# Input-projection weight loads and release of the attention-score PSUM bank in the fused decoder layer (per-slot load semaphores, new owner of the bank release)

A Trainium2 kernel in raw Bass, reviewed for correctness before it was run.

## The reference

~~~python
import numpy as np
import jax
import jax.numpy as jnp
def _softmax(x, axis=-1):
    return jax.nn.softmax(x, axis=axis)
def _gelu(x):
    return jax.nn.gelu(x, approximate=True)
def _silu(x):
    return jax.nn.silu(x)
def _sigmoid(x):
    return jax.nn.sigmoid(x)
def _layernorm(x, axis=-1, eps=1e-05):
    m = jnp.mean(x, axis=axis, keepdims=True)
    v = jnp.var(x, axis=axis, keepdims=True)
    return (x - m) / jnp.sqrt(v + eps)
def _scatter_add(tgt, idx, src, axis=0):
    return tgt.at[idx].add(src)
def _segment_sum(src, seg, n):
    return jax.ops.segment_sum(src, seg, n)
kernel_name = 'mk_decoder_postln_d1_seqx_r4_b1d858'
def setup_inputs(seed: int=0):
    np.random.seed(seed)
    _w = jnp.asarray
    def _rec_inputs():
        import jax
        import jax.numpy as jnp
        _rk = jax.random.key(seed)
        x = 7.22e-05 + 1 * jax.random.normal(jax.random.fold_in(_rk, 1), (4, 512, 512), jnp.float32)
        _lenS = 512 - jax.random.randint(jax.random.fold_in(_rk, 7), (4,), 0, max(1, 512 // 4) + 1, jnp.int32)
        _lenS2 = 512 - jax.random.randint(jax.random.fold_in(_rk, 8), (4,), 0, max(1, 512 // 4) + 1, jnp.int32)
        _ctx_1024P = jax.random.normal(jax.random.fold_in(_rk, 11), (4, 16, 256), jnp.float32)
        _ctx_1024c = jax.random.dirichlet(jax.random.fold_in(_rk, 511), 0.3 * jnp.ones((16,), jnp.float32), (4, 512))
        _ctx_1024t = jnp.einsum('bsk,bkd->bsd', _ctx_1024c, _ctx_1024P)
        _ctx_1024t = _ctx_1024t * jax.lax.rsqrt(jnp.mean(jnp.square(_ctx_1024t)) + 1e-12) * 0.953939
        ctx_1024 = 2.81802e-05 + 1.00001 * (_ctx_1024t + 0.3 * jax.random.normal(jax.random.fold_in(_rk, 611), (4, 512, 256), jnp.float32))
        return (x, ctx_1024)
    x, ctx_1024 = _rec_inputs()
    def _L0_attn_setup():
        import jax, jax.numpy as jnp
        import numpy as np
        from jax import lax
        B, L, H = (2, 256, 512)
        E, N, TR, K = (1024, 16, 128, 4)
        key = jax.random.key(seed)
        ks = jax.random.split(key, 10)
        s = lambda d: 1.0 / np.sqrt(d)
        return {'input_states': jax.random.normal(ks[0], (B, L, H), jnp.float32), 'W_in': jax.random.normal(ks[1], (H, 2 * E), jnp.float32) * s(H), 'conv_kernel': jax.random.normal(ks[2], (E, 1, K), jnp.float32) * s(K), 'conv_bias': jax.random.normal(ks[3], (E,), jnp.float32) * 0.01, 'W_x': jax.random.normal(ks[4], (E, TR + 2 * N), jnp.float32) * s(E), 'W_dt': jax.random.normal(ks[5], (TR, E), jnp.float32) * s(TR), 'b_dt': jax.random.normal(ks[6], (E,), jnp.float32) * 0.01, 'W_out': jax.random.normal(ks[7], (E, H), jnp.float32) * s(E), 'A_log': jax.random.uniform(ks[8], (E, N), jnp.float32, 0.0, 2.0), 'D': jax.random.normal(ks[9], (E,), jnp.float32)}
    _L0_attn_all = _L0_attn_setup()
    _L0_attn_in = {k: v for k, v in _L0_attn_all.items() if k in ('W_in', 'conv_kernel', 'conv_bias', 'W_x', 'W_dt', 'b_dt', 'W_out', 'A_log', 'D')}
    del _L0_attn_all
    def _L0_xattn_setup():
        import jax, jax.numpy as jnp
        import numpy as np
        key = jax.random.key(seed)
        ks = jax.random.split(key, 6)
        B, L, N, C, D = (8, 128, 512, 256, 128)
        return {'teacher_logits': jax.random.normal(ks[0], (B, L, N), dtype=jnp.float32), 'teacher_features': jax.random.normal(ks[1], (B, N, C), dtype=jnp.float32), 'Wq': jax.random.normal(ks[2], (D, C), dtype=jnp.float32) * (1.0 / np.sqrt(C)), 'bq': jnp.zeros((D,), dtype=jnp.float32), 'Wk': jax.random.normal(ks[3], (D, C), dtype=jnp.float32) * (1.0 / np.sqrt(C)), 'bk': jnp.zeros((D,), dtype=jnp.float32)}
    _L0_xattn_all = _L0_xattn_setup()
    _L0_xattn_in = {k: v for k, v in _L0_xattn_all.items() if k in ('Wq', 'bq', 'Wk', 'bk')}
    del _L0_xattn_all
    def _L0_ffn_setup():
        import jax, jax.numpy as jnp
        import numpy as np
        QMAX = 127.0
        QMIN = -128.0
        key = jax.random.key(seed)
        k1, k2, k3 = jax.random.split(key, 3)
        B, N, D, O = (4, 1024, 512, 512)
        x = jax.random.normal(k1, (B, N, D), dtype=jnp.float32)
        weight = jax.random.normal(k2, (O, D), dtype=jnp.float32)
        bias = jax.random.normal(k3, (O,), dtype=jnp.float32)
        return {'x': x, 'weight': weight, 'bias': bias}
    _L0_ffn_all = _L0_ffn_setup()
    _L0_ffn_in = {k: v for k, v in _L0_ffn_all.items() if k in ('weight', 'bias')}
    del _L0_ffn_all
    return {'x': x, 'ctx_1024': ctx_1024, 'L0_attn_W_in': _L0_attn_in['W_in'], 'L0_attn_conv_kernel': _L0_attn_in['conv_kernel'], 'L0_attn_conv_bias': _L0_attn_in['conv_bias'], 'L0_attn_W_x': _L0_attn_in['W_x'], 'L0_attn_W_dt': _L0_attn_in['W_dt'], 'L0_attn_b_dt': _L0_attn_in['b_dt'], 'L0_attn_W_out': _L0_attn_in['W_out'], 'L0_attn_A_log': _L0_attn_in['A_log'], 'L0_attn_D': _L0_attn_in['D'], 'L0_xattn_Wq': _L0_xattn_in['Wq'], 'L0_xattn_bq': _L0_xattn_in['bq'], 'L0_xattn_Wk': _L0_xattn_in['Wk'], 'L0_xattn_bk': _L0_xattn_in['bk'], 'L0_ffn_weight': _L0_ffn_in['weight'], 'L0_ffn_bias': _L0_ffn_in['bias']}
def reference(x, ctx_1024, L0_attn_W_in, L0_attn_conv_kernel, L0_attn_conv_bias, L0_attn_W_x, L0_attn_W_dt, L0_attn_b_dt, L0_attn_W_out, L0_attn_A_log, L0_attn_D, L0_xattn_Wq, L0_xattn_bq, L0_xattn_Wk, L0_xattn_bk, L0_ffn_weight, L0_ffn_bias):
    import jax
    import jax.numpy as jnp
    def _L0_attn_ref(input_states, W_in, conv_kernel, conv_bias, W_x, W_dt, b_dt, W_out, A_log, D):
        import jax, jax.numpy as jnp
        import numpy as np
        from jax import lax
        B, L, H = (2, 256, 512)
        E, N, TR, K = (1024, 16, 128, 4)
        b, l, _ = input_states.shape
        dtype = input_states.dtype
        proj = jnp.einsum('blh,he->bel', input_states, W_in)
        hidden, gate = jnp.split(proj, 2, axis=1)
        x = lax.conv_general_dilated(hidden, conv_kernel, window_strides=(1,), padding=((K - 1, K - 1),), feature_group_count=E)[..., :l]
        hidden = jax.nn.silu(x + conv_bias[None, :, None])
        hs_ble = hidden.transpose(0, 2, 1)
        ssm_p = jnp.einsum('ble,ed->bld', hs_ble, W_x)
        dt, Bm, Cm = jnp.split(ssm_p, [TR, TR + N], axis=-1)
        dts = jax.nn.softplus(jnp.einsum('blr,re->ble', dt, W_dt) + b_dt)
        A = -jnp.exp(A_log.astype(jnp.float32))
        dA = jnp.exp(dts[..., None] * A[None, None])
        dBu = dts[..., None] * Bm[:, :, None, :] * hs_ble[..., None]
        def step(state, inp):
            a, bu, c = inp
            state = a * state + bu
            y = jnp.einsum('ben,bn->be', state.astype(dtype), c)
            return (state, y)
        init = jnp.zeros((b, E, N), dtype=dtype)
        _, ys = lax.scan(step, init, (dA.transpose(1, 0, 2, 3), dBu.transpose(1, 0, 2, 3), Cm.transpose(1, 0, 2)))
        scan_out = ys.transpose(1, 2, 0)
        y = (scan_out + hidden * D[None, :, None]) * jax.nn.silu(gate)
        return jnp.einsum('bel,eh->blh', y, W_out)
    def _L0_xattn_ref(teacher_logits, teacher_features, Wq, bq, Wk, bk):
        import jax, jax.numpy as jnp
        import numpy as np
        query = jnp.einsum('bnc,dc->bnd', teacher_features, Wq) + bq
        key = jnp.einsum('bnc,dc->bnd', teacher_features, Wk) + bk
        energy = jnp.einsum('bnd,bmd->bnm', query, key)
        attention = jax.nn.softmax(energy, axis=-1)
        x_m = jnp.einsum('bln,bmn->blm', teacher_logits, attention)
        return x_m
    def _L0_ffn_ref(x, weight, bias):
        import jax, jax.numpy as jnp
        import numpy as np
        QMAX = 127.0
        QMIN = -128.0
        w_max = jnp.clip(jnp.max(jnp.abs(weight), axis=1, keepdims=True), 1e-08, None)
        w_scale = w_max / QMAX
        w_q = jnp.clip(jnp.round(weight / w_scale), QMIN, QMAX).astype(jnp.int8)
        w_scale = w_scale.squeeze(1).astype(jnp.float32)
        x_max = jnp.max(jnp.abs(x), axis=2, keepdims=True)
        x_scale = jnp.maximum(x_max / QMAX, 1e-12)
        x_q = jnp.clip(jnp.round(x / x_scale), QMIN, QMAX).astype(jnp.int8)
        acc = jnp.einsum('bnd,od->bno', x_q.astype(jnp.int32), w_q.astype(jnp.int32))
        y = acc.astype(jnp.float32) * x_scale.astype(jnp.float32) * w_scale[None, None, :]
        y = y + bias
        return y.astype(x.dtype)
    x = _layernorm(x + _L0_attn_ref(x, L0_attn_W_in, L0_attn_conv_kernel, L0_attn_conv_bias, L0_attn_W_x, L0_attn_W_dt, L0_attn_b_dt, L0_attn_W_out, L0_attn_A_log, L0_attn_D), axis=-1)
    x = _layernorm(x + _L0_xattn_ref(x, ctx_1024, L0_xattn_Wq, L0_xattn_bq, L0_xattn_Wk, L0_xattn_bk), axis=-1)
    x = _layernorm(x + _L0_ffn_ref(x, L0_ffn_weight, L0_ffn_bias), axis=-1)
    return x
_drawn_inputs = setup_inputs
def setup_inputs(seed=0):
    import zlib
    import numpy as np
    out = dict(_drawn_inputs(seed))
    spreads = {'L0_xattn_bq': (0.0, 0.1), 'L0_xattn_bk': (0.0, 2.0)}
    factors = {'L0_attn_conv_bias': 6.081, 'L0_attn_b_dt': 24.012}
    for name, (base, spread) in spreads.items():
        noise = np.random.default_rng([zlib.crc32(name.encode()), seed]).standard_normal(out[name].shape)
        drawn = base * np.exp(spread * noise) if base else spread * noise
        out[name] = jnp.asarray(drawn.astype(out[name].dtype))
    for name, factor in factors.items():
        out[name] = (out[name] * factor).astype(out[name].dtype)
    return out
~~~

## The kernel before

This version failed with a semaphore race:

~~~text
SemaphoreRace: PE (I-5623) waits for semaphore $105 w_in_tile_loaded >= 16, which can be met by SP (I-52) (incremented it to 16) and also by SP (I-57) (incremented it to 48): on hardware the wait may pass after either.
~~~

~~~python
from contextlib import ExitStack
import concourse.bass as bass
from concourse import mybir
ALU = mybir.AluOpType
ACT = mybir.ActivationFunctionType
F32 = mybir.dt.float32
BF16 = mybir.dt.bfloat16
AX_X = mybir.AxisListType.X
P = 128
NB = 4
T = 512
H = 512
KH = H // P
E = 1024
NE = E // P
N = 16
TR = 128
KC = 4
CT = 256
NQ = 4
NJ = N // 4
UNITS = NE * NQ
TT = T // P
RING = 6
QMAX = 127.0
ROUND = 12582912.0
EPS = 1e-5
def items(b, g):
    keys = []
    before, after = 0 <= b - 1, b + 1 < NB
    n = NE * b + g // 4
    if before and g in WO_AT:
        keys.append(("wo", b - 1, WO_AT.index(g)))
    if before and g in ATTN_AT:
        keys += [(kind, b - 1, i) for kind, i in ATTN_AT[g]]
    if after and 8 <= g < 8 + 2 * NE and g % 2 == 0:
        keys.append(("h", b + 1, (g - 8) // 2))
    if before:
        for kind, first in (("xt", 14), ("av", 15), ("qt", 19), ("ff", 20)):
            if g >= first and (g - first) % 2 == 0 and (g - first) // 2 < TT:
                keys.append((kind, b - 1, (g - first) // 2))
    if after and g == 24:
        keys.append(("dt", b + 1, 0))
    if after and g == 25:
        keys.append(("bc", b + 1, 0))
    if g % 4 == 1 and 0 <= n - 1 < NB * NE:
        keys.append(("g", (n - 1) // NE, (n - 1) % NE))
    if g % 4 == 3 and 0 <= n + 2 < NB * NE:
        keys.append(("z", (n + 2) // NE, (n + 2) % NE))
    if b == -1 and g in (28, 29):
        keys += [("w", 0, 2 * (g - 28)), ("w", 0, 2 * (g - 28) + 1)]
    if b == -1 and g == 30:
        keys.append(("ws", 0, 0))
    return keys
WO_AT = [3, 4, 6, 7]
ATTN_AT = {8: [("q", 0), ("k", 0)], 9: [("en", 0), ("en", 1)], 11: [("at", 0), ("en", 2)],
           12: [("at", 1), ("en", 3)], 13: [("at", 2)], 14: [("at", 3)]}
STEPS = [(b, g) for b in range(-1, NB + 1) for g in range(UNITS)]
def norm_order():
    return [key for b, g in STEPS for key in items(b, g) if key[0] in ("wo", "av", "ff")]
def decoder_layer(nc, x, xT, ctxT, w_in, conv_k, conv_b, w_x, w_dt, b_dt, w_out, a_log, d_skip,
                  wqT, bq, wkT, bk, ffn_w, ffn_b, out):
    order = [key for b, g in STEPS for key in items(b, g)]
    turn = {key: (n % 2, n // 2) for n, key in enumerate(order)}
    temp = {key: m for m, key in enumerate(k for k in order if k[0] in "hzg")}
    wuse = [key for key in order if key[0] in "hg"]
    norm = {key: n for n, key in enumerate(norm_order())}
    bc_dram = nc.dram_tensor("bc_rows", [NB, 2 * N, T], F32).ap()
    with ExitStack() as ctx:
        def sb(name, shape, dt=F32):
            return ctx.enter_context(nc.sbuf_tensor(name, shape, dt))
        def sem(name):
            return ctx.enter_context(nc.semaphore(name))
        Win = sb("Win", [P, 3, KH, P])
        Wx = sb("Wx", [P, NE, TR + 2 * N])
        Wdt = sb("Wdt", [P, E])
        WfT = sb("WfT", [P, KH, H], BF16)
        ident = sb("ident", [P, P])
        identb = sb("identb", [P, P], BF16)
        sel = sb("sel", [P, P])
        Aneg = sb("Aneg", [P, UNITS, NJ])
        ck = sb("ck", [P, NE, KC])
        cb = sb("cb", [P, NE])
        bdt = sb("bdt", [P, NE])
        Dsk = sb("Dsk", [P, NE])
        bqk = sb("bqk", [P, 2])
        ones = sb("ones", [P, 1])
        neghalf = sb("neghalf", [P, 1])
        wscale = sb("wscale", [P, KH])
        winv = sb("winv", [P, KH])
        ws_bc = sb("ws_bc", [P, H])
        xTs = sb("xTs", [P, 2, KH, T])
        hs = sb("hs", [P, 2, NE, T])
        dts = sb("dts", [P, 3, T])
        du = sb("du", [P, 3, T])
        dt_s = sb("dt_s", [P, T])
        Bb = sb("Bb", [P, NJ, T])
        Cb = sb("Cb", [P, NJ, T])
        ta = sb("ta", [P, 2, T])
        tb = sb("tb", [P, 2, T])
        dA = sb("dA", [P, 2, NJ, T])
        st = sb("st", [P, RING, NJ, T])
        x1 = sb("x1", [P, TT, H])
        wide = sb("wide", [P, NE, H])
        Wout = wide[:]
        x1T = wide[:, 0:KH, :]
        attT = wide[:, KH:2 * KH, :]
        small = sb("small", [P, 5 * T])
        cT = small[:, 0:2 * T].rearrange("p (k t) -> p k t", k=CT // P)
        att = small[:, 0:2 * T].rearrange("p (s t) -> p s t", s=2)
        qk = small[:, 2 * T:4 * T].rearrange("p (s t) -> p s t", s=2)
        Wqk = small[:, 4 * T:5 * T].rearrange("p (s k d) -> p s k d", s=2, k=CT // P)
        xq = small[:, 0:T].bitcast(BF16).rearrange("p (s t) -> p s t", s=2)
        xqT = small[:, T:2 * T].bitcast(BF16).rearrange("p (s k t) -> p s k t", s=2, k=KH)
        ffo = small[:, 2 * T:3 * T]
        bc_s = small[0:2 * N, 3 * T:4 * T]
        bias_bc = small[:, 4 * T:5 * T]
        stats = sb("stats", [P, 6])
        mv = sb("mv", [P, 4, 2])
        var = sb("var", [P, 4])
        rstd = sb("rstd", [P, 4])
        nmax = sb("nmax", [P, 2])
        esum = sb("esum", [P, 2])
        rsum = sb("rsum", [P, 2])
        xsc = sb("xsc", [P, TT])
        xinv = sb("xinv", [P, 1])
        psum = [ctx.enter_context(nc.psum_tensor(f"bank{i}", [P, 512], F32)) for i in range(4)]
        dt_rep, y_acc = psum[0], psum[1]
        du_rep = [psum[2], psum[3]]
        dBu = ctx.enter_context(nc.psum_tensor("dBu", [P, 2, 512], F32))
        G = [ctx.enter_context(nc.psum_tensor(f"dense{i}", [P, 512], F32)) for i in range(2)]
        s_conv_c = sem("conv_constants_loaded")
        s_act_c = sem("act_constants_loaded")
        s_wx = sem("wx_loaded")
        s_wf = sem("ffn_weight_loaded")
        s_xT = sem("xT_loaded")
        s_win = sem("w_in_tile_loaded")
        s_wout = sem("w_out_loaded")
        s_xr = sem("x_loaded")
        s_ctx = sem("ctx_loaded")
        s_bias = sem("ffn_bias_loaded")
        s_maskset = sem("maskset")
        s_masks = sem("masks")
        s_ae = sem("a_exp")
        s_prep = sem("prep")
        s_wq = sem("ffn_weight_quantized")
        s_full = [sem("dense_full0"), sem("dense_full1")]
        s_free = [sem("dense_free0"), sem("dense_free1")]
        s_c0 = sem("conv_started")
        s_conv = sem("conv_done")
        s_tanh = sem("tanh_done")
        s_temp = sem("temp_free")
        s_hs = sem("hs_ready")
        s_bc = sem("bc_copied")
        s_bcw = sem("bc_stored")
        s_bcb = sem("bc_spread")
        s_zw = sem("softplus_step")
        s_dts = sem("dts_ready")
        s_gt = sem("gate_tanh")
        s_dtf = sem("dt_rep_full")
        s_duf = sem("du_rep_full")
        s_dA = sem("dA_ready")
        s_mul = sem("dBu_done")
        s_scan = sem("scan_done")
        s_p = sem("cs_done")
        s_ys = sem("y_summed")
        s_y = sem("y_ready")
        s_mx = sem("score_max")
        s_ex = sem("score_exp")
        s_att = sem("att_ready")
        s_var = sem("variance_ready")
        s_rstd = sem("rstd_ready")
        s_ln1 = sem("ln1_done")
        s_xq = sem("xq_ready")
        s_ln3 = sem("ln3_done")
        s_out = sem("stored")
        s_chain = sem("vector_chain")
        def product_done(eng, key):
            bank, n = turn[key]
            eng.wait_ge(s_full[bank], n + 1)
        def product_read(eng, key):
            bank, n = turn[key]
            eng.wait_ge(s_free[bank], n + 1)
        block = ctx.enter_context(nc.Block())
        @block.sync
        def _(sp):
            def load_w(n):
                if n >= len(wuse):
                    return
                if n >= 3:
                    product_done(sp, wuse[n - 3])
                kind, _, i = wuse[n]
                sp.dma_start(Win[:, n % 3], w_in[i + (NE if kind == "g" else 0)]).then_inc(s_win, 16)
            def load_xT(b):
                if b >= 2:
                    product_done(sp, ("g", b - 2, NE - 1))
                sp.dma_start(xTs[:, b % 2], xT[b].rearrange("(k p) t -> p k t", p=P)).then_inc(s_xT, 16)
            load_w(0)
            load_xT(0)
            for dst, src in ((ck[:], conv_k.rearrange("(e p) k -> p e k", p=P)), (cb[:], conv_b)):
                sp.dma_start(dst, src).then_inc(s_conv_c, 16)
            load_w(1)
            load_w(2)
            sp.dma_start(Wx[:], w_x.rearrange("(e p) n -> p e n", p=P)).then_inc(s_wx, 16)
            sp.dma_start(Wdt[:], w_dt).then_inc(s_wx, 16)
            sp.dma_start(x1[:], ffn_w.rearrange("(i p) d -> p i d", p=P)).then_inc(s_wf, 16)
            for b, g in STEPS:
                scanned = 0 <= b < NB
                for key in items(b, g):
                    if key[0] in "hg":
                        load_w(wuse.index(key) + 3)
                if scanned and g == 0:
                    sp.wait_ge(s_bcw, 16 * (b + 1))
                    if b:
                        sp.wait_ge(s_mul, 2 * UNITS * b)
                        sp.wait_ge(s_p, UNITS * b)
                    rows = bc_dram[b].rearrange("(c j n) t -> c n j t", c=2, n=4)
                    for c, dst in enumerate((Bb, Cb)):
                        for n in range(4):
                            sp.dma_start(dst[32 * n:32 * n + 32, :, :],
                                         rows[c, n:n + 1].to_broadcast([32, NJ, T])).then_inc(s_bcb, 16)
                if scanned and g == 2 and b + 1 < NB:
                    load_xT(b + 1)
                if b >= 1 and g == 10:
                    product_done(sp, ("k", b - 1, 0))
                    sp.dma_start(bias_bc, ffn_b.to_broadcast([P, H])).then_inc(s_bias, 16)
                if b + 1 < NB and g == 27:
                    sp.wait_ge(s_bc, b + 2)
                    sp.dma_start(bc_dram[b + 1], bc_s).then_inc(s_bcw, 16)
                if b >= 1 and g >= 23 and g % 2 == 1 and g <= 29:
                    i = (g - 23) // 2
                    sp.wait_ge(s_ln3, TT * (b - 1) + i + 1)
                    sp.dma_start(out[b - 1, i * P:(i + 1) * P, :], x1[:, i, :]).then_inc(s_out, 16)
                if scanned and g == 28:
                    product_done(sp, ("av", b - 1, TT - 1) if b else ("ws", 0, 0))
                    sp.dma_start(wide[:], w_out.rearrange("(e p) n -> p e n", p=P)).then_inc(s_wout, 16)
                if scanned and g == 30:
                    if b:
                        sp.wait_ge(s_out, 16 * TT * b)
                    else:
                        sp.wait_ge(s_wq, KH + 1)
                    sp.dma_start(x1[:], x[b].rearrange("(i p) h -> p i h", p=P)).then_inc(s_xr, 16)
                    if b + 1 < NB:
                        sp.wait_ge(s_bcw, 16 * (b + 2))
                    sp.dma_start(cT, ctxT[b].rearrange("(k p) t -> p k t", p=P)).then_inc(s_ctx, 16)
                    for n, w in enumerate((wqT, wkT)):
                        sp.dma_start(Wqk[:, n], w.rearrange("(k p) d -> p k d", p=P)).then_inc(s_ctx, 16)
            sp.wait_ge(s_out, 16 * TT * NB)
        @block.gpsimd
        def _(pool):
            for dst in (ident, sel):
                nc.gpsimd.memset(dst[:], 0.0).then_inc(s_maskset, 1)
            nc.gpsimd.memset(identb[:], 0.0).then_inc(s_maskset, 1)
            nc.gpsimd.memset(ones[:], 1.0).then_inc(s_masks, 1)
            nc.gpsimd.memset(neghalf[:], -0.5).then_inc(s_maskset, 1)
            pool.wait_ge(s_maskset, 4)
            for dst in (ident, identb):
                nc.gpsimd.affine_select(out=dst[:], in_=dst[:], compare_op=ALU.not_equal, fill=1.0,
                                        base=0, pattern=[[-1, P]], channel_multiplier=1).then_inc(s_masks, 1)
            for n, d in enumerate(range(-3, 4)):
                if n:
                    pool.wait_ge(s_masks, 3 + n)
                nc.gpsimd.affine_select(out=sel[:], in_=sel[:], compare_op=ALU.not_equal, fill=1.0,
                                        base=32 * d, pattern=[[-1, P]], channel_multiplier=1).then_inc(s_masks, 1)
            for b, g in STEPS:
                if 0 <= b < NB:
                    u = UNITS * b + g
                    if g == 0:
                        pool.wait_ge(s_bcb, 16 * 8 * (b + 1))
                    pool.wait_ge(s_scan, 2 * (u + 1))
                    s = st[:, u % RING].rearrange("p j t -> p (j t)")
                    nc.gpsimd.tensor_tensor(s, s, Cb[:].rearrange("p j t -> p (j t)"), ALU.mult).then_inc(s_p, 1)
                for key in items(b, g):
                    if key in norm:
                        n = norm[key]
                        pool.wait_ge(s_var, n + 1)
                        nc.gpsimd.tensor_tensor(rstd[:, n % 4:n % 4 + 1], var[:, n % 4:n % 4 + 1],
                                                neghalf[:], ALU.pow).then_inc(s_rstd, 1)
        NMASKS = 1 + 2 + 7
        @block.scalar
        def _(act):
            act.dma_start(Aneg[:], a_log).then_inc(s_act_c, 16)
            act.dma_start(bdt[:], b_dt).then_inc(s_act_c, 16)
            act.dma_start(Dsk[:], d_skip).then_inc(s_act_c, 16)
            act.dma_start(bqk[:, 0:1], bq).then_inc(s_act_c, 16)
            act.dma_start(bqk[:, 1:2], bk).then_inc(s_act_c, 16)
            act.wait_ge(s_act_c, 80)
            nc.scalar.activation(Aneg[:], Aneg[:], ACT.Exp).then_inc(s_ae, 1)
            def full(key):
                product_done(act, key)
                return G[turn[key][0]], s_free[turn[key][0]]
            def temp_slot(key):
                m = temp[key]
                if m >= 2:
                    act.wait_ge(s_temp, m - 1)
                return ta[:, m % 2, :], tb[:, m % 2, :]
            def hid_front(b, i):
                ps, _ = full(("h", b, i))
                a, _ = temp_slot(("h", b, i))
                if b == 0 and i == 0:
                    act.wait_ge(s_prep, 1)
                nc.scalar.activation(a, ps[:], ACT.Identity, scale=ck[:, i, KC - 1:KC],
                                     bias=cb[:, i:i + 1]).then_inc(s_c0, 1)
            def hid_back(b, i):
                m = temp[("h", b, i)]
                act.wait_ge(s_conv, NE * b + i + 1)
                nc.scalar.activation(tb[:, m % 2, :], ta[:, m % 2, :], ACT.Tanh).then_inc(s_tanh, 1)
            def soft(b, e):
                ps, free = full(("z", b, e))
                a, t = temp_slot(("z", b, e))
                n = 3 * (NE * b + e)
                nc.scalar.activation(t, ps[:], ACT.Abs, bias=bdt[:, e:e + 1]).then_inc(s_zw, 1)
                nc.scalar.activation(a, ps[:], ACT.Relu, bias=bdt[:, e:e + 1]).then_inc(free, 1)
                act.wait_ge(s_zw, n + 1)
                nc.scalar.activation(t, t, ACT.Exp, scale=-1.0).then_inc(s_zw, 1)
                act.wait_ge(s_zw, n + 2)
                nc.scalar.activation(t, t, ACT.Ln, bias=ones[:, 0:1]).then_inc(s_zw, 1)
            def exps(b, g):
                u = UNITS * b + g
                act.wait_ge(s_dtf, u + 1)
                if u < 2:
                    act.wait_ge(s_prep, 2)
                else:
                    act.wait_ge(s_scan, 2 * (u - 1))
                for j in range(NJ):
                    last = nc.scalar.activation(dA[:, u % 2, j, 1:T], dt_rep[:, 1:T], ACT.Exp,
                                                scale=Aneg[:, g, j:j + 1])
                last.then_inc(s_dA, 1)
            def copied(key, dst, view):
                ps, free = full(key)
                nc.scalar.copy(dst, view(ps)).then_inc(free, 1)
            def wide_rows(ps):
                return ps[:].rearrange("p (k t) -> p k t", k=KH)
            def low_rows(ps):
                return ps[:, 0:H // 2].bitcast(BF16).rearrange("p (k t) -> p k t", k=KH)
            pending = []
            for b, g in STEPS:
                if 0 <= b < NB:
                    exps(b, g)
                for args in pending:
                    hid_back(*args)
                pending = []
                for kind, kb, i in items(b, g):
                    key = (kind, kb, i)
                    if kind == "h":
                        hid_front(kb, i)
                        pending = [(kb, i)]
                    elif kind == "z":
                        soft(kb, i)
                    elif kind == "g":
                        ps, _ = full(key)
                        _, t = temp_slot(key)
                        nc.scalar.activation(t, ps[:], ACT.Tanh, scale=0.5).then_inc(s_gt, 1)
                    elif kind == "w":
                        copied(key, WfT[:, :, i * P:(i + 1) * P], low_rows)
                    elif kind == "ws":
                        copied(key, ws_bc[:], lambda ps: ps[:])
                    elif kind == "dt":
                        copied(key, dt_s[:], lambda ps: ps[:])
                    elif kind == "bc":
                        ps, free = full(key)
                        nc.scalar.copy(bc_s, ps[0:2 * N, :]).then_inc(s_bc, 1)
                        act.wait_ge(s_bc, kb + 1)
                        act.sem_inc(free, 1)
                    elif kind in "qk":
                        n = "qk".index(kind)
                        ps, free = full(key)
                        nc.scalar.activation(qk[:, n, :], ps[:], ACT.Identity, bias=bqk[:, n:n + 1]).then_inc(free, 1)
                    elif kind == "en":
                        act.wait_ge(s_mx, TT * kb + i + 1)
                        if i >= 2:
                            product_done(act, ("at", kb, i - 2))
                        ps, _ = full(key)
                        nc.scalar.activation(att[:, i % 2, :], ps[:], ACT.Exp, bias=nmax[:, i % 2:i % 2 + 1],
                                             accum_out=esum[:, i % 2:i % 2 + 1]).then_inc(s_ex, 1)
                    elif kind == "at":
                        copied(key, attT[:, :, i * P:(i + 1) * P], wide_rows)
                    elif kind == "xt":
                        copied(key, x1T[:, :, i * P:(i + 1) * P], wide_rows)
                    elif kind == "qt":
                        copied(key, xqT[:, i % 2], low_rows)
        @block.vector
        def _(dve):
            V = nc.vector
            chain = [0]
            def link(ins):
                chain[0] += 1
                ins.then_inc(s_chain, 1)
                dve.wait_ge(s_chain, chain[0])
            def full(key):
                product_done(dve, key)
                return G[turn[key][0]], s_free[turn[key][0]]
            def rounded(dst, src, between, inverse):
                link(V.tensor_scalar(between, src, inverse, ROUND, ALU.mult, ALU.add))
                return V.tensor_scalar(dst, between, ROUND, None, ALU.subtract)
            def norm_front(key, i):
                n = norm[key]
                link(V.bn_stats(stats[:], x1[:, i, :]))
                link(V.bn_aggr(mv[:, n % 4, :], stats[:]))
                V.tensor_scalar(var[:, n % 4:n % 4 + 1], mv[:, n % 4, 1:2], EPS, None, ALU.add).then_inc(s_var, 1)
            def norm_back(key, i, done):
                n = norm[key]
                dve.wait_ge(s_rstd, n + 1)
                ins = V.tensor_scalar(x1[:, i, :], x1[:, i, :], mv[:, n % 4, 0:1], rstd[:, n % 4:n % 4 + 1],
                                      ALU.subtract, ALU.mult)
                if done is None:
                    link(ins)
                else:
                    ins.then_inc(done, 1)
                    dve.wait_ge(done, TT * key[1] + i + 1)
            def hid_front(b, i):
                ps, free = full(("h", b, i))
                c = ta[:, temp[("h", b, i)] % 2, :]
                dve.wait_ge(s_c0, NE * b + i + 1)
                for k in range(1, KC):
                    link(V.scalar_tensor_tensor(c[:, k:T], ps[:, 0:T - k], ck[:, i, KC - 1 - k:KC - k],
                                                c[:, k:T], ALU.mult, ALU.add))
                dve.sem_inc(s_conv, 1)
                dve.sem_inc(free, 1)
            def hid_back(b, i):
                m = temp[("h", b, i)]
                dve.wait_ge(s_tanh, NE * b + i + 1)
                V.scalar_tensor_tensor(hs[:, b % 2, i, :], tb[:, m % 2, :], 1.0, ta[:, m % 2, :],
                                       ALU.add, ALU.mult).then_inc(s_hs, 1)
                dve.wait_ge(s_hs, NE * b + i + 1)
                dve.sem_inc(s_temp, 1)
            def soft(b, e):
                m = temp[("z", b, e)]
                n = NE * b + e
                dve.wait_ge(s_zw, 3 * (n + 1))
                if n >= 3:
                    dve.wait_ge(s_duf, 4 * (n - 2))
                link(V.tensor_tensor(dts[:, n % 3, :], tb[:, m % 2, :], ta[:, m % 2, :], ALU.add))
                V.tensor_tensor(du[:, n % 3, :], dts[:, n % 3, :], hs[:, b % 2, e, :], ALU.mult).then_inc(s_dts, 1)
                dve.wait_ge(s_dts, n + 1)
                dve.sem_inc(s_temp, 1)
            def gate(b, e):
                ps, free = full(("g", b, e))
                m = temp[("g", b, e)]
                dve.wait_ge(s_gt, NE * b + e + 1)
                link(V.scalar_tensor_tensor(ta[:, m % 2, :], tb[:, m % 2, :], 1.0, ps[:], ALU.add, ALU.mult))
                dve.sem_inc(free, 1)
            def finish(b, e):
                n = NE * b + e
                m = temp[("g", b, e)]
                y = hs[:, b % 2, e, :]
                dve.wait_ge(s_ys, n + 1)
                link(V.scalar_tensor_tensor(y, y, Dsk[:, e:e + 1], y_acc[:], ALU.mult, ALU.add))
                V.scalar_tensor_tensor(y, y, 0.5, ta[:, m % 2, :], ALU.mult, ALU.mult).then_inc(s_y, 1)
                dve.wait_ge(s_y, n + 1)
                dve.sem_inc(s_temp, 1)
            def unit(b, g):
                u = UNITS * b + g
                dve.wait_ge(s_duf, u + 1)
                if g == 0:
                    dve.wait_ge(s_bcb, 16 * 8 * (b + 1))
                if u >= RING:
                    dve.wait_ge(s_ys, (u - RING) // 4 + 1)
                for h in range(2):
                    V.tensor_tensor(dBu[:], du_rep[u % 2][:, None, :].to_broadcast([P, 2, T]),
                                    Bb[:, 2 * h:2 * h + 2, :], ALU.mult).then_inc(s_mul, 1)
                    dve.wait_ge(s_mul, 2 * u + h + 1)
                    if h == 0:
                        dve.wait_ge(s_dA, u + 1)
                    V.tensor_tensor_scan(st[:, u % RING, 2 * h:2 * h + 2, :].rearrange("p j t -> p (j t)"),
                                         dA[:, u % 2, 2 * h:2 * h + 2, :].rearrange("p j t -> p (j t)"),
                                         dBu[:].rearrange("p j t -> p (j t)"), 0.0,
                                         ALU.mult, ALU.add).then_inc(s_scan, 1)
                    dve.wait_ge(s_scan, 2 * u + h + 1)
            def quantize_weight():
                dve.wait_ge(s_wf, 16)
                for i in range(KH):
                    link(V.tensor_reduce(wscale[:, i:i + 1], x1[:, i, :], AX_X, ALU.max, apply_absolute_value=True))
                link(V.tensor_scalar(wscale[:], wscale[:], 1e-8, None, ALU.max))
                link(V.tensor_scalar(wscale[:], wscale[:], 1 / QMAX, None, ALU.mult))
                link(V.reciprocal(winv[:], wscale[:]))
                for i in range(KH):
                    if i:
                        dve.wait_ge(s_wq, i)
                    if i >= 2:
                        product_done(dve, ("w", 0, i - 2))
                    rounded(xq[:, i % 2, :], x1[:, i, :], ffo, winv[:, i:i + 1]).then_inc(s_wq, 1)
                for i in range(KH):
                    ins = V.tensor_scalar(x1T[:, i, 0:P], sel[:], 0.0, wscale[:, i:i + 1], ALU.mult, ALU.add)
                ins.then_inc(s_wq, 1)
            dve.wait_ge(s_conv_c, 32)
            link(V.tensor_scalar(ck[:], ck[:], 0.5, None, ALU.mult))
            V.tensor_scalar(cb[:], cb[:], 0.5, None, ALU.mult).then_inc(s_prep, 1)
            link(V.memset(dA[:, :, :, 0:1], 0.0))
            dve.wait_ge(s_ae, 1)
            V.tensor_scalar(Aneg[:], Aneg[:], -1.0, None, ALU.mult).then_inc(s_prep, 1)
            pending = []
            norms = {}
            for s, (b, g) in enumerate(STEPS):
                if 0 <= b < NB:
                    unit(b, g)
                if b == -1 and g == 28:
                    quantize_weight()
                n = NE * b + g // 4 - 1
                if g % 4 == 2 and 0 <= n < NB * NE:
                    finish(n // NE, n % NE)
                for args in pending:
                    hid_back(*args)
                pending = []
                for kind, kb, i in norms.pop(s, []):
                    key = (kind, kb, i)
                    if kind == "wo":
                        norm_back(key, i, s_ln1)
                    elif kind == "ff":
                        norm_back(key, i, s_ln3)
                    elif kind == "en":
                        dve.wait_ge(s_ex, TT * kb + i + 1)
                        dve.sem_inc(s_free[turn[key][0]], 1)
                        link(V.reciprocal(rsum[:, i % 2:i % 2 + 1], esum[:, i % 2:i % 2 + 1]))
                        V.tensor_scalar(att[:, i % 2, :], att[:, i % 2, :], rsum[:, i % 2:i % 2 + 1], None,
                                        ALU.mult).then_inc(s_att, 1)
                    else:
                        norm_back(key, i, None)
                        sc = xsc[:, i:i + 1]
                        link(V.tensor_reduce(sc, x1[:, i, :], AX_X, ALU.max, apply_absolute_value=True))
                        link(V.tensor_scalar(sc, sc, 1 / QMAX, 1e-12, ALU.mult, ALU.max))
                        link(V.reciprocal(xinv[:], sc))
                        if i >= 2:
                            product_done(dve, ("qt", kb, i - 2))
                        rounded(xq[:, i % 2, :], x1[:, i, :], ffo, xinv[:, 0:1]).then_inc(s_xq, 1)
                        dve.wait_ge(s_xq, TT * kb + i + 1)
                for kind, kb, i in items(b, g):
                    key = (kind, kb, i)
                    if kind == "h":
                        hid_front(kb, i)
                        pending = [(kb, i)]
                    elif kind == "z":
                        soft(kb, i)
                    elif kind == "g":
                        gate(kb, i)
                    elif kind == "en":
                        ps, _ = full(key)
                        if i >= 2:
                            dve.wait_ge(s_ex, TT * kb + i - 1)
                        V.tensor_reduce(nmax[:, i % 2:i % 2 + 1], ps[:], AX_X, ALU.max, negate=True).then_inc(s_mx, 1)
                        norms.setdefault(s + 1, []).append(key)
                    elif kind in ("wo", "av"):
                        if kind == "wo" and i == 0:
                            dve.wait_ge(s_xr, 16 * (kb + 1))
                        ps, free = full(key)
                        link(V.tensor_tensor(x1[:, i, :], ps[:], x1[:, i, :], ALU.add))
                        dve.sem_inc(free, 1)
                        norm_front(key, i)
                        norms.setdefault(s + 2, []).append(key)
                    elif kind == "ff":
                        ps, free = full(key)
                        if kb == 0 and i == 0:
                            product_read(dve, ("ws", 0, 0))
                        link(V.scalar_tensor_tensor(ffo, ps[:], xsc[:, i:i + 1], ws_bc[:], ALU.mult, ALU.mult))
                        dve.sem_inc(free, 1)
                        dve.wait_ge(s_bias, 16 * (kb + 1))
                        link(V.tensor_tensor(ffo, ffo, bias_bc, ALU.add))
                        link(V.tensor_tensor(x1[:, i, :], x1[:, i, :], ffo, ALU.add))
                        norm_front(key, i)
                        norms.setdefault(s + 2, []).append(key)
        @block.tensor
        def _(pe):
            def bank_of(key):
                bank, n = turn[key]
                if n:
                    pe.wait_ge(s_free[bank], n)
                return G[bank], s_full[bank]
            def product(key, pairs, rows=P):
                ps, done = bank_of(key)
                for n, (lhsT, rhs) in enumerate(pairs):
                    mm = nc.tensor.matmul(ps[0:rows, :], lhsT, rhs, start=n == 0, stop=n == len(pairs) - 1)
                mm.then_inc(done, 1)
            def turned(key, src, identity, low=False):
                ps, done = bank_of(key)
                dst = ps[:, 0:H // 2].bitcast(BF16) if low else ps[:]
                for k in range(KH):
                    mm = nc.tensor.transpose(dst[:, k * P:(k + 1) * P], src[:, k * P:(k + 1) * P], identity)
                mm.then_inc(done, 1)
            def spread(u):
                n, q = u // NQ, u % NQ
                rows = slice(32 * q, 32 * q + 32)
                pe.wait_ge(s_dts, n + 1)
                if u:
                    pe.wait_ge(s_dA, u)
                nc.tensor.matmul(dt_rep[:], sel[rows, :], dts[rows, n % 3, :], start=True, stop=True).then_inc(s_dtf, 1)
                if u >= 2:
                    pe.wait_ge(s_mul, 2 * (u - 1))
                nc.tensor.matmul(du_rep[u % 2][:], sel[rows, :], du[rows, n % 3, :], start=True,
                                 stop=True).then_inc(s_duf, 1)
            def state_sum(n):
                pe.wait_ge(s_p, 4 * (n + 1))
                if n:
                    pe.wait_ge(s_y, n)
                for j in range(NJ):
                    for q in range(NQ):
                        mm = nc.tensor.matmul(y_acc[32 * q:32 * q + 32, :], sel[:, 0:32],
                                              st[:, (4 * n + q) % RING, j, :], start=j == 0, stop=j == NJ - 1)
                mm.then_inc(s_ys, 1)
            pe.wait_ge(s_masks, NMASKS)
            for b, g in STEPS:
                u = UNITS * b + g + 1
                if 0 <= u < NB * UNITS:
                    spread(u)
                for kind, kb, i in items(b, g):
                    key = (kind, kb, i)
                    cols = slice(i * P, (i + 1) * P)
                    if kind in "hg":
                        n = wuse.index(key)
                        pe.wait_ge(s_win, 16 * (n + 1))
                        if kind == "h" and i == 0:
                            pe.wait_ge(s_xT, 16 * (kb + 1))
                        product(key, [(Win[:, n % 3, k, :], xTs[:, kb % 2, k, :]) for k in range(KH)])
                    elif kind == "dt":
                        pe.wait_ge(s_wx, 32)
                        pe.wait_ge(s_hs, NE * (kb + 1))
                        product(key, [(Wx[:, e, 0:TR], hs[:, kb % 2, e, :]) for e in range(NE)])
                    elif kind == "bc":
                        product(key, [(Wx[:, e, TR:TR + 2 * N], hs[:, kb % 2, e, :]) for e in range(NE)], rows=2 * N)
                    elif kind == "z":
                        if i == 0:
                            product_read(pe, ("dt", kb, 0))
                        product(key, [(Wdt[:, cols], dt_s[:])])
                    elif kind == "w":
                        pe.wait_ge(s_wq, i + 1)
                        turned(key, xq[:, i % 2, :], identb[:], low=True)
                    elif kind == "ws":
                        pe.wait_ge(s_wq, KH + 1)
                        ps, done = bank_of(key)
                        for k in range(KH):
                            mm = nc.tensor.matmul(ps[:, k * P:(k + 1) * P], x1T[:, k, 0:P], ident[:],
                                                  start=True, stop=True)
                        mm.then_inc(done, 1)
                    elif kind == "wo":
                        if i == 0:
                            pe.wait_ge(s_wout, 16 * (kb + 1))
                            pe.wait_ge(s_y, NE * (kb + 1))
                        product(key, [(hs[:, kb % 2, e, cols], Wout[:, e, :]) for e in range(NE)])
                    elif kind in "qk":
                        pe.wait_ge(s_ctx, 48 * (kb + 1))
                        product(key, [(Wqk[:, "qk".index(kind), k, :], cT[:, k, :]) for k in range(CT // P)])
                    elif kind == "en":
                        if i == 0:
                            product_read(pe, ("q", kb, 0))
                            product_read(pe, ("k", kb, 0))
                        product(key, [(qk[:, 0, cols], qk[:, 1, :])])
                    elif kind == "at":
                        pe.wait_ge(s_att, TT * kb + i + 1)
                        turned(key, att[:, i % 2, :], ident[:])
                    elif kind == "xt":
                        pe.wait_ge(s_ln1, TT * kb + i + 1)
                        turned(key, x1[:, i, :], ident[:])
                    elif kind == "av":
                        product_read(pe, ("xt", kb, i))
                        if i == 0:
                            product_read(pe, ("at", kb, TT - 1))
                        product(key, [(x1T[:, k, cols], attT[:, k, :]) for k in range(KH)])
                    elif kind == "qt":
                        pe.wait_ge(s_xq, TT * kb + i + 1)
                        turned(key, xq[:, i % 2, :], identb[:], low=True)
                    elif kind == "ff":
                        product_read(pe, ("qt", kb, i))
                        product(key, [(xqT[:, i % 2, k, :], WfT[:, k, :]) for k in range(KH)])
                n = NE * b + g // 4 - 1
                if g % 4 == 1 and 0 <= n < NB * NE:
                    state_sum(n)
_OUT = ((4, 512, 512), "float32")
def kernel(**inputs):
    import numpy as np
    import concourse.bacc as bacc
    from concourse.bass_utils import run_bass_kernel_spmd
    a = {k.replace("L0_", ""): np.asarray(v) for k, v in inputs.items()}
    def columns(v):
        return v.reshape(-1, P).T
    arrays = {
        "x": a["x"],
        "xT": a["x"].transpose(0, 2, 1),
        "ctxT": a["ctx_1024"].transpose(0, 2, 1),
        "w_in": a["attn_W_in"].reshape(KH, P, 2 * NE, P).transpose(2, 1, 0, 3),
        "conv_k": a["attn_conv_kernel"][:, 0, :],
        "conv_b": columns(a["attn_conv_bias"]),
        "w_x": a["attn_W_x"],
        "w_dt": a["attn_W_dt"],
        "b_dt": columns(a["attn_b_dt"]),
        "w_out": a["attn_W_out"],
        "a_log": a["attn_A_log"].reshape(UNITS, 32, NJ, 4).transpose(3, 1, 0, 2).reshape(P, UNITS, NJ),
        "d_skip": columns(a["attn_D"]),
        "wqT": a["xattn_Wq"].T,
        "bq": a["xattn_bq"].reshape(P, 1),
        "wkT": a["xattn_Wk"].T,
        "bk": a["xattn_bk"].reshape(P, 1),
        "ffn_w": a["ffn_weight"],
        "ffn_b": a["ffn_bias"].reshape(1, H),
    }
    arrays = {k: np.ascontiguousarray(v) for k, v in arrays.items()}
    nc = bacc.Bacc("TRN2", target_bir_lowering=False, num_devices=1)
    aps = [nc.dram_tensor(k, v.shape, mybir.dt.from_np(v.dtype), kind="ExternalInput").ap()
           for k, v in arrays.items()]
    out = nc.dram_tensor("out", _OUT[0], F32, kind="ExternalOutput").ap()
    decoder_layer(nc, *aps, out)
    r = run_bass_kernel_spmd(nc, [arrays], core_ids=[0])
    return r.results[0]["out"]
~~~

## The change

The kernel runs a four-batch decoder layer (selective-scan mixer, cross attention, int8 feed-forward, three post-norms) as one pipeline over five engines with hand-written semaphores. The change gives each of the three `Win` slots its own load semaphore, so that a wait by the tensor engine names exactly one transfer in flight. It also lets the scalar engine release the attention-score bank as soon as its exponential has finished. The vector engine no longer releases that bank one step later.

~~~diff
--- before.py
+++ after.py
@@ -133,9 +133,9 @@
         s_act_c = sem("act_constants_loaded")
         s_wx = sem("wx_loaded")
         s_wf = sem("ffn_weight_loaded")
         s_xT = sem("xT_loaded")
-        s_win = sem("w_in_tile_loaded")
+        s_win = [sem(f"w_in_slot{i}_loaded") for i in range(3)]
         s_wout = sem("w_out_loaded")
         s_xr = sem("x_loaded")
         s_ctx = sem("ctx_loaded")
         s_bias = sem("ffn_bias_loaded")
@@ -189,9 +189,9 @@
                     return
                 if n >= 3:
                     product_done(sp, wuse[n - 3])
                 kind, _, i = wuse[n]
-                sp.dma_start(Win[:, n % 3], w_in[i + (NE if kind == "g" else 0)]).then_inc(s_win, 16)
+                sp.dma_start(Win[:, n % 3], w_in[i + (NE if kind == "g" else 0)]).then_inc(s_win[n % 3], 16)
             def load_xT(b):
                 if b >= 2:
                     product_done(sp, ("g", b - 2, NE - 1))
                 sp.dma_start(xTs[:, b % 2], xT[b].rearrange("(k p) t -> p k t", p=P)).then_inc(s_xT, 16)
@@ -369,11 +369,13 @@
                     elif kind == "en":
                         act.wait_ge(s_mx, TT * kb + i + 1)
                         if i >= 2:
                             product_done(act, ("at", kb, i - 2))
-                        ps, _ = full(key)
+                        ps, free = full(key)
                         nc.scalar.activation(att[:, i % 2, :], ps[:], ACT.Exp, bias=nmax[:, i % 2:i % 2 + 1],
                                              accum_out=esum[:, i % 2:i % 2 + 1]).then_inc(s_ex, 1)
+                        act.wait_ge(s_ex, TT * kb + i + 1)
+                        act.sem_inc(free, 1)
                     elif kind == "at":
                         copied(key, attT[:, :, i * P:(i + 1) * P], wide_rows)
                     elif kind == "xt":
                         copied(key, x1T[:, :, i * P:(i + 1) * P], wide_rows)
@@ -509,9 +511,8 @@
                     elif kind == "ff":
                         norm_back(key, i, s_ln3)
                     elif kind == "en":
                         dve.wait_ge(s_ex, TT * kb + i + 1)
-                        dve.sem_inc(s_free[turn[key][0]], 1)
                         link(V.reciprocal(rsum[:, i % 2:i % 2 + 1], esum[:, i % 2:i % 2 + 1]))
                         V.tensor_scalar(att[:, i % 2, :], att[:, i % 2, :], rsum[:, i % 2:i % 2 + 1], None,
                                         ALU.mult).then_inc(s_att, 1)
                     else:
@@ -605,9 +606,9 @@
                     key = (kind, kb, i)
                     cols = slice(i * P, (i + 1) * P)
                     if kind in "hg":
                         n = wuse.index(key)
-                        pe.wait_ge(s_win, 16 * (n + 1))
+                        pe.wait_ge(s_win[n % 3], 16 * (n // 3 + 1))
                         if kind == "h" and i == 0:
                             pe.wait_ge(s_xT, 16 * (kb + 1))
                         product(key, [(Win[:, n % 3, k, :], xTs[:, kb % 2, k, :]) for k in range(KH)])
                     elif kind == "dt":
~~~

## The check

The check is the build for the chip, then a run in the instruction-level simulator with its race detector on. The run must end, and the outputs must be finite and agree with the reference within bounds. The ways it can end:

A. it passes
B. a data race: two accesses to the same memory (SBUF, PSUM or DRAM) that nothing orders, a PSUM bank conflict among them
C. a semaphore race: a wait that different increments can meet, or an increment or clear that is not ordered with a wait and can change what the wait sees
D. deadlock or hang: instructions wait on each other for ever, whether the build finds the cycle, the simulator stops, or the run times out
E. NaN or inf turns up in an output or on the way
F. wrong values: finite, but they differ from the reference by more than the check allows
G. a read of memory that was never written or still holds another tile's data, or an access out of bounds
H. the build refuses the kernel: no space, an operand or instruction that the hardware rules do not allow, or a check of the builder such as low-precision accumulation
I. the chip stops the program with an error

## The review, before the run

**Weight ring.** `load_w(n)` now increments `s_win[n % 3]`, and PE waits `16 * (n // 3 + 1)`. Load n is issued only after `product_done(sp, wuse[n - 3])`. That product ran after PE's previous wait on the same slot, so each slot has one transfer in flight and every wait has one possible source. The three unguarded first loads now go to three semaphores. The Trainium skill ("DMA: Bandwidth & Descriptors") asks for one semaphore per in-flight slot.

**Other DMA semaphores.**
- `s_conv_c` 32, `s_act_c` 80, `s_wx` 32, `s_ctx` 48(kb+1), `s_bcb` 128(b+1) and `s_out` 64b all wait for the full total.
- `s_xT`: the second load, at (0,2), follows SP's `s_bc` wait. That depends on PE's `bc`, which comes after PE's wait for 16.
- `s_bcb`: the next eight loads wait for `s_mul` and `s_p`, so DVE and Pool have passed their waits.
- `s_bias`, `s_xr`, `s_wout`: the next load follows `s_ln3`, `s_out` or the last `av` product.

**Score bank.** DVE reads it for the maximum, then `s_mx`, then ACT's Exp, then `s_ex`, then `act.sem_inc(free, 1)`. Both readers have finished before PE reuses the bank.

The old placement would have locked up. In step 9 the items are en0, en1, g, and g takes en0's bank. DVE's `gate` waits for g in step 9, while the release stood in DVE's step 10. With ACT releasing, that cycle is gone. Every key still releases exactly once: ACT for z, dt, bc, w, ws, q, k, en, at, xt, qt; DVE for h, g, wo, av, ff. ACT and DVE both increment `s_free`, but release n+1 needs product n, which waited for release n, so the increments are totally ordered.

**Deadlock elsewhere.**
- `spread(U+1)` needs `exps(U)` and unit U-1. `exps(U)` needs unit U-2.
- Unit u needs `state_sum((u-6)//4)`, at PE step u-1 or earlier.
- `ta`/`tb`: frees follow allocation order. The tightest cases, such as z at 11 after g at 9, free at step 10.
- at0..at3 at 11..14 need DVE's steps 10, 10, 12, 13. qt at 19, 21, 23, 25 need 17, 19, 21, 23.
- Pool's `pow` order equals DVE's `norm_front` order, including ff0 (20) before av3 (21).

**Aliased memory.**
- `cT`/`att`/`xq`/`xqT`: ctx loads follow `s_out` (batch 0: `s_wq` and `ws`). PE's in-order products separate the later uses.
- `bc_s` shares `qk[:,1]`. SP waits for `s_bcw` before the ctx load that q depends on.
- `bias_bc` over `Wqk`: guarded by k's product. The reverse direction is guarded by `s_ln3`.
- `wide`: reloaded after av3. `hs`: overwritten from step 9, after wo3 is consumed at 7. `dt_s`: ACT has already consumed z(b,7).
- `dts`/`du`: `s_duf >= 4*(n-2)` covers the slot.

**PSUM.** Eight banks are used. `y_acc` accumulates four groups in separate 32-partition quadrants. The Trainium skill ("PSUM — Partial Sum Buffer") describes clearing per bank and quadrant, so `start=j == 0` per quadrant is sound. No DVE instruction takes two PSUM tensors.

**Values.**
- Causal conv taps, halved-tanh SiLU, softplus as relu plus ln, and `Aneg` and B/C row layouts match the reference.
- The zeroed first column of `dA` resets the scan at each state boundary.
- Int8 products reach at most about 8.3 million, exact in fp32. Multiplying by a reciprocal may flip a rare rounding by one step.

**Uninitialised reads.** None found. `ones`, `sel` and the identities reach every consumer through PE's mask wait.

**Least trust.** The long transitive orderings through `small`, and places such as `soft`, where DVE reads Relu's output under Ln's increment and so relies on ACT completing in order. The earlier report concerned the first weight wait, so it says little about what lies behind it.

Chances: A 0.72, B 0.08, C 0.05, D 0.05, E 0.01, F 0.05, G 0.02, H 0.01, I 0.01.

Forecast: A

## The result

The version passed the check.

## Why

The version passed. Two places carried most of the risk, and the earlier run decides only the first.

**Weight slots.** The earlier run stopped at PE's wait for `w_in_tile_loaded >= 16`, which SP's I-52 or I-57 could meet. I-57's count of 48 is three loads of 16. `load_w(0)`, `load_w(1)` and `load_w(2)` wait for no product, so all three transfers could be in flight on one semaphore. Part-increments of the later ones could have filled the count before the first tile had landed.

Now load n increments `s_win[n % 3]`, and PE waits for `16 * (n // 3 + 1)`. From n = 3 on, `product_done(sp, wuse[n - 3])` stands before the load. That product follows PE's previous wait on the same slot, so each wait has one transfer that can meet it.

A slip here: keeping the old threshold `16 * (n + 1)`. On PE the wait for tile 1 stands before product 1, and on SP `load_w(4)` stands behind `product_done` of that product. PE would wait for 32 in slot 1, which holds only 16 until load 4, and load 4 would wait for PE (not run).

**Score bank.** DVE's maximum increments `s_mx`. ACT waits for it and runs Exp, waits for `s_ex`, and only then executes `act.sem_inc(free, 1)`. So both readers of the bank have finished when PE may write it again.

The old release could not have worked for b = 1, 2 and 3. The items of step 9 are en0, en1, g. Banks alternate, so g takes en0's bank. On DVE, `gate` stands in step 9 and the old release in step 10. On PE, product g stands behind `pe.wait_ge(s_free[bank], n)`. DVE would wait for g, and PE for DVE's release. The earlier run stopped at the weight race, so this lock-up is read from the code (not run).

Two slips here:
- Without `act.wait_ge(s_ex, TT * kb + i + 1)`, nothing would tie the release to the end of Exp, and PE could overwrite scores still being read (not run).
- With DVE's old `sem_inc` kept as well, `s_free` would run ahead by one more with each score product, and later products could start before their bank was read (not run).

Releases from ACT and DVE on one `s_free` cannot swap: the next product in that bank waits for the previous release.

**State ring.** Unit u waits for `(u - RING) // 4 + 1` sums before it reuses a slot. With RING = 4 the pipeline would lock. On DVE, unit 4's wait for the first sum stands before its multiplies. On PE at step 5, `spread(6)` waits for `s_mul >= 10`, unit 4's second multiply, and stands before `state_sum(0)`. Six slots move that wait to unit 6 (not run with fewer).

**y_acc.** The four groups use `y_acc[32 * q:32 * q + 32, :]`, one quadrant each, so each `start=j == 0` clears only its own bits.

**Numbers.** An int8 product sum is at most 512 × 127 × 127 = 8,258,048, below 2^24. The pass shows that any roundings flipped by the reciprocals stay within the bounds.

As read, neither edit alone would have sufficed: without the first the reported race remains, and without the second step 9 locks up (neither was run). The evidence does not settle how wide the numeric margin is, or how the kernel behaves with other timings.

## On a chip

Some orderings rest on one engine finishing its instructions in issue order: `soft` lets DVE read Relu's output after Ln's increment, and in `exps` only the last of four activations increments `s_dA`. The Trainium skill ("VectorE: DVE Perf Modes") reports stale same-engine reads without a semaphore, which is a related but different hazard, and nothing shown tests these places on silicon. DMA timing and the accuracy of the activation tables on the chip are likewise not shown.

## The review in hindsight

The forecast was right. Two steps decided it. The first was the count for the weight ring, which showed that a slot's next load stands behind a product that follows PE's last wait on that slot. The second was listing step 9 as "en0, en1, g" and seeing that g takes en0's bank. That explained why the release had to move, although the earlier report named only the weight wait.

The review also did not take the repaired report as proof of the rest. It checked the remaining DMA semaphores for a second transfer that could meet the wait, except `s_wf`, which has a single load, and `s_bcw`, whose count it did not trace, and checked that every dense key releases its bank exactly once.

"The old placement would have locked up" is a reading, though a sound one: the earlier run stopped before that point. The list was short on what a missing `act.wait_ge(s_ex, ...)` would have done, but the chain it gave includes that wait.

## What to carry to other kernels

When several transfers can be in flight at once, give each buffer slot its own semaphore, recount the threshold per slot, and check that the next load of a slot stands behind the last wait on it. When the release of a shared bank moves to another engine, list the bank's users in code order and check that no engine must pass a later user's wait before it reaches the release. Put a wait for the reader's completion before a bare semaphore increment. A race report may name only one of several faults, so trace what lies behind it too.
